# A change to a kernel

A Trainium2 kernel in raw Bass. Each change is traced through the code before it is run; then its result is given, and at the end why.

## The inputs

From the reference program:

~~~python
kernel_name = 'mk_conv_attn_hybrid_d2_conv_nhwc384_0b9d5f'
~~~

The reference program's inputs, by name, type and shape:

~~~text
x: float32 [8, 32, 32, 384]
L0_conv_qkv_w: float32 [384, 1152]
L0_conv_qkv_b: float32 [1152]
L0_conv_proj_w: float32 [384, 384]
L0_conv_proj_b: float32 [384]
L0_conv_rel_pos_h: float32 [63, 64]
L0_conv_rel_pos_w: float32 [63, 64]
L1_attn_Wq: float32 [384, 384]
L1_attn_Wk: float32 [384, 384]
L1_attn_Wv: float32 [384, 384]
L1_attn_Wo: float32 [384, 384]
L1_attn_bo: float32 [384]
L1_ffn_c_fc_1: float32 [1536, 32]
L1_ffn_c_fc_2: float32 [1, 12]
L1_ffn_c_proj_1: float32 [32, 1536]
L1_ffn_c_proj_2: float32 [12, 1]
~~~

## The kernel

This version passes the check below. Parts that the changes do not touch are left out, as marked.

~~~python
from contextlib import ExitStack
import concourse.bass as bass
from concourse import mybir
F32 = mybir.dt.float32
F16 = mybir.dt.float16
BF16 = mybir.dt.bfloat16
ALU = mybir.AluOpType
ACT = mybir.ActivationFunctionType
AX = mybir.AxisListType
P = 128
IMG = 32
T = IMG * IMG
NT = T // P
C = 384
NC_ = C // P
NH = 6
HD = 64
NPAIR = NH // 2
BANK = 512
NREL = 2 * IMG - 1
GC = 12
FF = 1536
NF = FF // P
FA, FB = 32, 12
SCALE = HD ** -0.5
MSCALE = 64.0
MASKED = -1.0e30
BETWEEN = {0: (0, 1), 1: (2,), 3: (3,)}
ROW_AFTER = 5
RING = 4
ROW_LEAD = 3
NORM_STEPS = (9, 23, 27)
LAG = 3
STORES = 32
VW = 2 * HD + 1
def slot(h):
    return (h % 2) * NPAIR + h // 2
def own(h):
    return slice(0, HD) if h % 2 == 0 else slice(HD, P)
def other(h):
    return slice(HD, P) if h % 2 == 0 else slice(0, HD)
def crows(h):
    return slice(0, HD + 1) if h % 2 == 0 else slice(0, P)
def mrow(h):
    return HD if h % 2 == 0 else 0
class Mem:
    def xin_hi(self, c, t0, t1):
        return self.xin[:, t0:t1, c * P:(c + 1) * P].bitcast(F16)[:, :, 0:P]
    def xin_lo(self, c, t0, t1):
        return self.xin[:, t0:t1, c * P:(c + 1) * P].bitcast(F16)[:, :, P:2 * P]
def allocate(nc, ctx, m):
    def sb(name, shape, dt):
        return ctx.enter_context(nc.sbuf_tensor(name, shape, dt))
# ... lines 54 to 82 left out
    m.qb = sb("qb", [P, NH, T], F16)
# ... lines 84 to 101 left out
    m.ps = ctx.enter_context(nc.psum_tensor("ps", [P, 8, BANK], F32))
class Prologue:
    NS = 5
    def __init__(self, nc, ctx, m, d, norm, qkv, stored):
# ... lines 106 to 122 left out
        self.loads = [ctx.enter_context(nc.semaphore(f"const_load{i}")) for i in range(self.NS)]
        names = ("ffn_in", "first_in", "rel_in", "biases_in", "hi_done", "lo_done", "ident_made", "group_made", "anti_made", "bv_made", "ka_made", "made",
                 "filled", "zeroed", "cp_mm", "cp_out", "c1_mm", "c1_hi", "c1_lo", "rel_mm", "rel_out", "rel_hi", "bias_hi", "bias_lo", "const_dve")
        self.s = {n: ctx.enter_context(nc.semaphore(f"const_{n}")) for n in names}
# ... lines 127 to 140 left out
    def weight_high(self, act, i):
        _, hi, _ = self.pieces[i]
        act.wait_ge(self.loads[i % self.NS], 16 * (i // self.NS + 1))
        self.nc.scalar.activation(hi, self.stage[i % self.NS], ACT.Copy).then_inc(self.s["hi_done"], 1)
    def weight_low(self, dve, i):
        _, hi, lo = self.pieces[i]
        dve.wait_ge(self.s["hi_done"], i + 1)
        self.nc.vector.tensor_tensor(lo, self.stage[i % self.NS], hi, ALU.subtract).then_inc(self.s["lo_done"], 1)
    def scalar(self, act):
        nc, m, d, s, norm, qkv = self.nc, self.m, self.d, self.s, self.norm, self.qkv
# ... lines 151 to 177 left out
    def vector(self, dve):
        nc, m, s, norm, qkv = self.nc, self.m, self.s, self.norm, self.qkv
        nc.vector.memset(m.kc[0:HD, NPAIR:NH, :], 0.0).then_inc(s["zeroed"], 1)
        nc.vector.memset(m.qc[0:HD, NPAIR:NH, :], 0.0)
        nc.vector.memset(m.kc[HD:HD + 1, 0:NPAIR, :], MSCALE)
        dve.wait_ge(s["zeroed"], 1)
        nc.vector.memset(m.kc[0:1, NPAIR:NH, :], MSCALE)
        for n in range(2 * NC_):
            dve.wait_ge(norm.s["copied"], norm.s.at("copied", n + 1))
            norm.stats(dve, n, n).then_inc(norm.s["stats"], 1)
            if n % 2 == 1:
# ... lines 189 to 234 left out
    def gpsimd(self, pool):
        nc, m, s, norm, qkv = self.nc, self.m, self.s, self.norm, self.qkv
        count = dict.fromkeys(("filled", "ident_made", "group_made", "anti_made", "bv_made", "ka_made", "made"), 0)
        def done(name):
            count[name] += 1
            pool.wait_ge(s[name], count[name])
        def fill(ap, value, made="filled"):
            nc.gpsimd.memset(ap, value).then_inc(s[made], 1)
            done(made)
        def carve(ap, op, fill_value, base, pattern, mult, made="filled"):
            nc.gpsimd.affine_select(out=ap, in_=ap, compare_op=op, fill=fill_value, base=base, pattern=pattern, channel_multiplier=mult).then_inc(s[made], 1)
            done(made)
# ... lines 247 to 279 left out
        for i in range(NPAIR):
            pool.wait_ge(qkv.s["lo"], qkv.s.at("lo", 2 * i + 2))
            for parity in range(2):
                qkv.turn(pool, 1, i, parity)
        pool.wait_ge(qkv.s["turned_lo"], qkv.s.at("turned_lo", NH))
        pool.wait_ge(s["biases_in"], 16 * 6)
    def tensor(self, pe):
# ... lines 287 to 316 left out
    def ready(self, pe):
        pe.wait_ge(self.s["lo_done"], len(self.pieces))
        pe.wait_ge(self.s["const_dve"], 1)
class Counters:
    def __init__(self, nc, ctx, prefix, **each):
        self.handles = {n: ctx.enter_context(nc.semaphore(f"{prefix}_{n}")) for n in each}
        self.each, self.image = each, 0
    def of(self, image):
        view = Counters.__new__(Counters)
        view.handles, view.each, view.image = self.handles, self.each, image
        return view
    def __getitem__(self, name):
        return self.handles[name]
    def at(self, name, n):
        return self.image * self.each[name] + n
def flat(ap):
    return ap.rearrange("p a b -> p (a b)")
def tiles(ap):
    return ap.rearrange("p (t q) -> p t q", q=P)
class Norm:
    COUNTS = dict(transposed=6, copied=6, stats=6, agg=3, mean_mm=1, mean_out=1, dev=2, dev2=1, var_mm=1, var_eps=1, rstd=1, shift=1,
                  normed=6, hi=6, lo=6)
    def __init__(self, nc, m, s):
        self.nc, self.m, self.s = nc, m, s
        self.mean_g, self.dev, self.tvar, self.veps, self.rstd, self.shift = (m.small[:, i, 0:NC_] for i in range(6))
    def held(self, n):
        return (self.m.hT, self.m.lT)[n % 2][:, NC_ - 1, :].bitcast(F32)
    def unit(self, n):
        c, hf = n // 2, n % 2
        return self.m.xin[:, 4 * hf:4 * hf + 4, c * P:(c + 1) * P]
    def transposes(self, pe, n, bank):
        c, hf = n // 2, n % 2
        for t in range(4 * hf, 4 * hf + 4):
            mm = self.nc.tensor.transpose(self.m.ps[:, bank, (t % 4) * P:(t % 4 + 1) * P], self.m.xin[:, t, c * P:(c + 1) * P], self.m.ident[:, :])
        return mm
    def copy(self, act, n, bank):
        self.nc.scalar.activation(self.unit(n), tiles(self.m.ps[:, bank, :]), ACT.Copy).then_inc(self.s["copied"], 1)
    def stats(self, dve, n, bank):
        return self.nc.vector.bn_stats(self.m.gstats[:, n % 2, :], self.m.ps[:, bank, :])
    def aggregate(self, dve, c):
        self.nc.vector.bn_aggr(self.m.gmv[:, c, :], self.m.gstats[:, :, :]).then_inc(self.s["agg"], 1)
        dve.wait_ge(self.s["agg"], self.s.at("agg", c + 1))
    def average(self, pe, bank, value):
        for i in range(NC_):
            near = [k for k in range(NC_) if abs(k - i) <= 1]
            for k in near:
                mm = self.nc.tensor.matmul(self.m.ps[:, bank, i:i + 1], self.m.group[:, k, i * P:(i + 1) * P], value(k),
                                           start=(k == near[0]), stop=(k == near[-1]))
        return mm
    def means(self, pe, bank):
        pe.wait_ge(self.s["agg"], self.s.at("agg", NC_))
        return self.average(pe, bank, lambda k: self.m.gmv[:, k, 0:1])
    def mean_out(self, dve, bank):
        return self.nc.vector.tensor_copy(self.mean_g, self.m.ps[:, bank, 0:NC_])
    def deviations(self, dve):
        nc, s, m = self.nc, self.s, self.m
        nc.vector.tensor_tensor(self.dev, m.gmv[:, :, 0], self.mean_g, ALU.subtract).then_inc(s["dev"], 1)
        dve.wait_ge(s["dev"], s.at("dev", 1))
        nc.vector.tensor_tensor(self.tvar, self.dev, self.dev, ALU.mult).then_inc(s["dev"], 1)
        dve.wait_ge(s["dev"], s.at("dev", 2))
        nc.vector.tensor_tensor(self.tvar, self.tvar, m.gmv[:, :, 1], ALU.add).then_inc(s["dev2"], 1)
    def variances(self, pe, bank):
        pe.wait_ge(self.s["dev2"], self.s.at("dev2", 1))
        return self.average(pe, bank, lambda k: self.tvar[:, k:k + 1])
    def eps(self, dve, bank):
        return self.nc.vector.tensor_scalar(self.veps, self.m.ps[:, bank, 0:NC_], 1e-5, None, ALU.add)
    def root(self, pool):
        self.nc.gpsimd.tensor_tensor(self.rstd, self.veps, self.m.minus_half[:, 0:NC_], ALU.pow).then_inc(self.s["rstd"], 1)
    def shifts(self, dve):
        dve.wait_ge(self.s["rstd"], self.s.at("rstd", 1))
        self.nc.vector.scalar_tensor_tensor(self.shift, self.mean_g, -1.0, self.rstd, ALU.mult, ALU.mult).then_inc(self.s["shift"], 1)
    def normalise(self, act, n):
        c, s = n // 2, self.s
        if n == 0:
            act.wait_ge(s["shift"], s.at("shift", 1))
        if n >= 2:
            act.wait_ge(s["lo"], s.at("lo", n - 1))
        self.nc.scalar.activation(tiles(self.held(n)), self.unit(n), ACT.Identity, scale=self.rstd[:, c:c + 1],
                                  bias=self.shift[:, c:c + 1]).then_inc(s["normed"], 1)
    def high(self, act, n):
        c, hf = n // 2, n % 2
        act.wait_ge(self.s["normed"], self.s.at("normed", n + 1))
        self.nc.scalar.activation(self.m.xin_hi(c, 4 * hf, 4 * hf + 4), tiles(self.held(n)), ACT.Copy).then_inc(self.s["hi"], 1)
    def low(self, pool, n):
        c, hf = n // 2, n % 2
        half = slice(4 * hf, 4 * hf + 4)
        pool.wait_ge(self.s["hi"], self.s.at("hi", n + 1))
        self.nc.gpsimd.tensor_tensor(self.m.xin_lo(c, 4 * hf, 4 * hf + 4), tiles(self.held(n)), self.m.xin_hi(c, 4 * hf, 4 * hf + 4),
                                     ALU.subtract).then_inc(self.s["lo"], 1)
class FirstNorm(Norm):
    COUNTS = dict(Norm.COUNTS, lo=3, lo_dve=3)
    def held(self, n):
        return (self.m.hT, self.m.lT)[n % 2][:, n // 2, :].bitcast(F32)
    def low_wait(self, eng, n):
        name = "lo" if n % 2 == 0 else "lo_dve"
        eng.wait_ge(self.s[name], self.s.at(name, n // 2 + 1))
    def normalise_dve(self, dve, n):
        c = n // 2
        self.nc.vector.tensor_scalar(tiles(self.held(n)), self.unit(n), self.rstd[:, c:c + 1], self.shift[:, c:c + 1],
                                     ALU.mult, ALU.add).then_inc(self.s["normed"], 1)
    def low(self, pool, n):
        self.subtract(pool, self.nc.gpsimd, n, "lo")
    def low_dve(self, dve, n):
        self.subtract(dve, self.nc.vector, n, "lo_dve")
    def subtract(self, eng, engine, n, name):
        c, hf = n // 2, n % 2
        half = slice(4 * hf, 4 * hf + 4)
        eng.wait_ge(self.s["hi"], self.s.at("hi", n + 1))
        engine.tensor_tensor(self.m.xin_lo(c, 4 * hf, 4 * hf + 4), tiles(self.held(n)), self.m.xin_hi(c, 4 * hf, 4 * hf + 4),
                             ALU.subtract).then_inc(self.s[name], 1)
    def ready(self, pe, c):
        for n in (2 * c, 2 * c + 1):
            self.low_wait(pe, n)
class Projections:
    COUNTS = (dict(mm=6, hi=12, lo=12, turned_hi=6, turned_lo=6, rel_mm=4, rel_hi=16, rel_lo=16, v_mm=8, v32=8, v_lo=8), dict(mm=6, hi=12, lo=12, v_mm=8, v32=8, v_lo=8))
    def __init__(self, nc, m, layer, s):
        self.nc, self.m, self.layer, self.s = nc, m, layer, s
        self.wh, self.wl = m.wqkv_hi[layer], m.wqkv_lo[layer]
        self.ka = m.ka0 if layer == 0 else m.qb
        self.copied = None
        self.order = (0, 1, 2, 3, 4, 5) if layer == 0 else (0, 3, 1, 4, 2, 5)
        self.bank = (4, 6, 2, 4, 2, 4) if layer == 0 else (0, 2, 4, 6, 0, 2)
        self.before = (0, 0, 0, 2, 6, 8) if layer == 0 else (0, 0, 0, 0, 2, 4)
    def high(self, k, t0, t1):
        return self.m.xin_hi(k, t0, t1) if self.layer == 0 else self.m.hT[:, k, t0 * P:t1 * P]
    def low(self, k, t0, t1):
        return self.m.xin_lo(k, t0, t1) if self.layer == 0 else self.m.lT[:, k, t0 * P:t1 * P]
    def out2(self, i):
        return flat(self.m.ps[:, self.bank[i]:self.bank[i] + 2, :])
    def pair_products(self, pe, i, input_ready=None, part=(0, 2 * 3 * NC_), channel_ready=None):
        nc, m, s = self.nc, self.m, self.s
        if self.before[i] and part[0] == 0:
            pe.wait_ge(s["lo"], s.at("lo", self.before[i]))
        steps = [(w, x, k) for k in range(NC_) for w, x in ((self.wh, self.high), (self.wh, self.low), (self.wl, self.high))]
        if input_ready is None:
            order = [(n, j) for n in range(len(steps)) for j in range(2)]
        else:
            order = [(n, j) for j in range(2) for n in range(len(steps))]
        for n, j in order[part[0]:part[1]]:
            w, x, k = steps[n]
            if input_ready is not None and n % 3 == 0:
                input_ready(pe, j, k)
            if channel_ready is not None and n % 3 == 0 and j == 0:
                channel_ready(pe, k)
            mm = nc.tensor.matmul(m.ps[:, self.bank[i] + j, :], w[:, k, self.order[i] * P:(self.order[i] + 1) * P], x(k, 4 * j, 4 * j + 4),
                                  start=(n == 0), stop=(n == len(steps) - 1))
        if part[1] == len(order):
            mm.then_inc(s["mm"], 1)
    def fill(self, pe, begin, end):
        each = 2 * 3 * NC_
        for i in range(begin // each, (end - 1) // each + 1):
            self.pair_products(pe, i, part=(max(begin - i * each, 0), min(end - i * each, each)))
    def pair_high(self, act, i, heads=(0, 1)):
        nc, m, s = self.nc, self.m, self.s
        act.wait_ge(s["mm"], s.at("mm", i + 1))
        f = self.order[i]
        for e in heads:
            h = 2 * (f % NPAIR) + e
            dst = m.qa if f < NPAIR else self.ka
            if self.layer == 0:
                nc.scalar.activation(dst[own(h), slot(h), :], self.out2(i)[own(h), :], ACT.Identity, bias=m.bqk[own(h), f:f + 1]).then_inc(s["hi"], 1)
            else:
                nc.scalar.activation(dst[own(h), slot(h), :], self.out2(i)[own(h), :], ACT.Copy).then_inc(s["hi"], 1)
    def pair_low(self, dve, i, heads=(0, 1)):
        nc, m, s, layer = self.nc, self.m, self.s, self.layer
        f = self.order[i]
        for e in heads:
            h = 2 * (f % NPAIR) + e
            is_q = f < NPAIR
            src = m.qa if is_q else self.ka
            if layer == 0:
                dst = m.qb[own(h), slot(h), :] if is_q else m.kc[own(h), slot(h), :]
            else:
                dst = m.qa[other(h), slot(h), :] if is_q else m.kc[own(h), slot(h), :]
            dve.wait_ge(s["hi"], s.at("hi", 2 * i + e + 1))
            if layer == 0:
                last = nc.vector.scalar_tensor_tensor(dst, self.out2(i)[own(h), :], m.bqk[own(h), f:f + 1], src[own(h), slot(h), :],
                                                      ALU.add, ALU.subtract)
            else:
                last = nc.vector.tensor_tensor(dst, self.out2(i)[own(h), :], src[own(h), slot(h), :], ALU.subtract)
            if is_q and self.copied is None:
                last = nc.vector.tensor_copy(m.qc[own(h), slot(h), :], src[own(h), slot(h), :])
            elif layer == 1:
                last = nc.vector.tensor_copy(self.ka[other(h), slot(h), :], src[own(h), slot(h), :])
            last.then_inc(s["lo"], 1)
    def copy_queries(self, sp, p):
        m, s = self.m, self.s
        sp.wait_ge(s["hi"], s.at("hi", 2 * p + 2))
        for h in (2 * p, 2 * p + 1):
            sp.dma_start(m.qc[own(h), slot(h), :], m.qa[own(h), slot(h), :]).then_inc(self.copied["queries"], 16)
    def turned(self, part, p, parity):
        src, dst = ((self.m.qa, self.m.hT), (self.m.qb, self.m.lT))[part]
        rows = own(parity)
        return (dst[rows, p, :].rearrange("p (w h) -> p w h", w=IMG),
                src[rows, parity * NPAIR + p, :].rearrange("p (h w) -> p w h", h=IMG))
    def turn(self, pool, part, p, parity):
        dst, src = self.turned(part, p, parity)
        self.nc.gpsimd.tensor_scalar(dst, src, 1.0, 0.0, ALU.mult, ALU.add).then_inc(self.s[("turned_hi", "turned_lo")[part]], 1)
    def turn_all(self, pool):
        s = self.s
        for p in range(NPAIR):
            pool.wait_ge(s["lo"], s.at("lo", 2 * p + 2))
            for part in range(2):
                for parity in range(2):
                    self.turn(pool, part, p, parity)
        pool.wait_ge(s["turned_lo"], s.at("turned_lo", NH))
    def rel_base(self, parity, axis):
        return (HD if parity == 0 else 0) + IMG * axis
    def rel_out(self, n):
        return self.m.ps[:, 2 * (1 - n % 2):2 * (1 - n % 2) + 2, :].rearrange("p k (i c) -> p (k i) c", c=P)[:, :, 0:NPAIR * IMG]
    def rel_products(self, pe, n):
        nc, m, s = self.nc, self.m, self.s
        if n >= 2:
            pe.wait_ge(s["rel_lo"], s.at("rel_lo", 4 * (n - 1)))
        if n == 0:
            pe.wait_ge(s["turned_hi"], s.at("turned_hi", NH))
            pe.wait_ge(s["turned_lo"], s.at("turned_lo", NH))
        for i in range(8):
            pos = 8 * n + i
            t0 = IMG - 1 - pos
            terms = ((m.rel_hi, m.qa, m.hT), (m.rel_hi, m.qb, m.lT), (m.rel_lo, m.qa, m.hT))
            for k, (r, q, turned) in enumerate(terms):
                for parity, axis in ((0, 0), (1, 0), (0, 1), (1, 1)):
                    rows = own(parity)
                    b = self.rel_base(parity, axis)
                    o = self.rel_out(n)[b:b + IMG, i, :].rearrange("p (s w) -> p s w", s=NPAIR)
                    x = q[rows, parity * NPAIR:(parity + 1) * NPAIR, :] if axis == 0 else turned[rows, :, :]
                    mm = nc.tensor.matmul(o, r[rows, axis, t0:t0 + IMG], x.rearrange("p s (a b) -> p s a b", a=IMG)[:, :, pos, :],
                                          start=(k == 0), stop=(k == 2), skip_group_check=True)
        mm.then_inc(s["rel_mm"], 1)
    def rel_views(self, r, buf):
        n, parity, axis = r // 4, r // 2 % 2, r % 2
        b = self.rel_base(parity, axis)
        src = self.rel_out(n)[b:b + IMG, :, :].rearrange("p i (s w) -> p i s w", s=NPAIR)
        full = buf[b:b + IMG, parity * NPAIR:(parity + 1) * NPAIR, :].rearrange("p s (h w) -> p s h w", h=IMG)
        if axis == 0:
            return src.rearrange("p i s w -> p s i w"), full[:, :, 8 * n:8 * n + 8, :]
        return src.rearrange("p i s h -> p s h i"), full[:, :, :, 8 * n:8 * n + 8]
    def rel_high(self, act, r):
        act.wait_ge(self.s["rel_mm"], self.s.at("rel_mm", r // 4 + 1))
        src, dst = self.rel_views(r, self.m.qa)
        self.nc.scalar.activation(dst, src, ACT.Copy).then_inc(self.s["rel_hi"], 1)
    def rel_low(self, dve, r):
        dve.wait_ge(self.s["rel_hi"], self.s.at("rel_hi", r + 1))
        src, hi = self.rel_views(r, self.m.qa)
        _, lo = self.rel_views(r, self.m.qb)
        self.nc.vector.tensor_tensor(lo, src, hi, ALU.subtract).then_inc(self.s["rel_lo"], 1)
    def v_products(self, pe, t, channels=range(NC_)):
        nc, m, s = self.nc, self.m, self.s
        if t == 0 and self.layer == 1:
            pe.wait_ge(s["lo"], s.at("lo", 8))
        if t >= 2:
            pe.wait_ge(s["v32"], s.at("v32", t - 1))
        steps = [(x, w, k) for k in range(NC_) for x, w in ((self.high, self.wh), (self.high, self.wl), (self.low, self.wh))]
        for n, (x, w, k) in enumerate(steps):
            if k not in channels:
                continue
            mm = nc.tensor.matmul(m.ps[:, 6 + t % 2, 0:C], flat_tile(x(k, t, t + 1)), w[:, k, 2 * C:3 * C],
                                  start=(n == 0), stop=(self.layer == 1 and n == len(steps) - 1))
        if channels[-1] < NC_ - 1:
            return
        if self.layer == 0:
            mm = nc.tensor.matmul(m.ps[:, 6 + t % 2, 0:C], m.ones16[:, :], m.bv16[:, :], start=False, stop=True)
        mm.then_inc(s["v_mm"], 1)
    def v_high(self, act, t):
        nc, m, s = self.nc, self.m, self.s
        act.wait_ge(s["v_mm"], s.at("v_mm", t + 1))
        nc.scalar.activation(m.v[:, t, :, 0:HD], m.ps[:, 6 + t % 2, 0:C].rearrange("p (h d) -> p h d", d=HD), ACT.Copy)
        nc.scalar.activation(m.o[:, t, :], m.ps[:, 6 + t % 2, 0:C], ACT.Copy).then_inc(s["v32"], 1)
    def v_low(self, pool, t):
        pool.wait_ge(self.s["v32"], self.s.at("v32", t + 1))
        self.nc.gpsimd.tensor_tensor(self.m.v[:, t, :, HD + 1:VW], self.m.o[:, t, :].rearrange("p (h d) -> p h d", d=HD), self.m.v[:, t, :, 0:HD],
                                     ALU.subtract).then_inc(self.s["v_lo"], 1)
def flat_tile(ap):
    return ap if len(ap.shape) == 2 else ap.rearrange("p t q -> p (t q)")
class Attention:
    COUNTS = (dict(scores=48, exp=48, hi=48, pl_dve=24, pl_pool=48, pv=48, use=116, free=116, combined=6, row=96, recip=12,
# ... lines 594 to 596 left out
    def __init__(self, nc, m, layer, s, proj, norm=None, next_in=None):
        self.nc, self.m, self.layer, self.s, self.proj, self.norm_, self.next_in = nc, m, layer, s, proj, norm, next_in
# ... lines 599 to 608 left out
        G = self.NG = len(self.groups)
# ... lines 610 to 642 left out
        self.index = {}
# ... lines 644 to 650 left out
    def even(self, i):
        return i % 2 == 0
    def wait_hi(self, eng, i):
        eng.wait_ge(self.s["hi"], self.s.at("hi", i + 1))
    def wait_lo(self, eng, i):
        eng.wait_ge(self.s["pl_pool"], self.s.at("pl_pool", i + 1))
        if not self.even(i):
            eng.wait_ge(self.s["pl_dve"], self.s.at("pl_dve", i // 2 + 1))
    def cols(self, i):
        hf, _, q0 = self.groups[i % self.NG]
        return (hf + 1) * BANK - q0
    def prologue_part(self, t):
        return self.prologue[self.beside_v[t]:self.beside_v[t + 1]]
    def early(self, i):
        return [u for u in self.uses_at[i][:2] if u[0] == "max" or u == ("row", 0)]
    def late(self, i):
        return self.uses_at[i][len(self.early(i)):]
    def bank(self, u):
        return self.banks[self.index[u]]
# ... lines 670 to 701 left out
    def score_tiles(self, pe, i):
# ... lines 703 to 721 left out
        if i == 0 and self.proj.copied:
            pe.wait_ge(self.proj.copied["queries"], self.proj.copied.at("queries", 16 * NH))
        if g == 0:
            pe.wait_ge(s["row"], s.at("row", 16 * (h + 1)))
# ... lines 726 to 777 left out
    def high_part(self, act, i):
        m, w = self.m, self.cols(i)
        act.wait_ge(self.s["exp"], self.s.at("exp", i + 1))
        if i >= RING:
            act.wait_ge(self.s["pv"], self.s.at("pv", i - RING + 1))
        self.nc.scalar.activation(m.ph[:, i % RING, :, 0:w], m.p32[:, i % RING, :, 0:w], ACT.Copy).then_inc(self.s["hi"], 1)
    def ot_high(self, act, u):
        _, c, hf = u
        act.wait_ge(self.s["use"], self.s.at("use", self.index[u] + 1))
        self.nc.scalar.activation(self.m.hT[:, c, hf * BANK:(hf + 1) * BANK], self.m.ps[:, self.bank(u), :], ACT.Copy).then_inc(self.s["ot_hi"], 1)
    def scalar(self, act):
        nc, m, s = self.nc, self.m, self.s
        for i in range(self.N):
# ... lines 791 to 796 left out
            for u in self.uses_at[i]:
                if u[0] == "ot":
                    self.ot_high(act, u)
                elif u[0] == "unit":
                    act.wait_ge(s["use"], s.at("use", self.index[u] + 1))
                    self.norm_.copy(act, u[1], self.bank(u))
            if i in self.norm_at:
# ... lines 804 to 809 left out
    def release(self, dve, u):
# ... lines 811 to 825 left out
        elif u[0] == "unit":
            n = u[1]
            dve.wait_ge(self.norm_.s["copied"], self.norm_.s.at("copied", n + 1))
            self.norm_.stats(dve, n, bank).then_inc(s["free"], 1)
            if n % 2 == 1:
# ... lines 831 to 846 left out
    def combine(self, dve, h):
        nc, m, s, both = self.nc, self.m, self.s, self.both
        dve.wait_ge(s["free"], s.at("free", self.index[("max", h, self.NTL - 1)] + 1))
        nc.vector.tensor_tensor(m.mxp[:, h % 2, 0, both], m.mxp[:, h % 2, 0, both], m.mxp[:, h % 2, 1, both], ALU.max).then_inc(s["combined"], 1)
    def low_part(self, eng, engine, i, sem, part):
        m, w = self.m, self.cols(i)
        self.wait_hi(eng, i)
        if i >= RING:
            eng.wait_ge(self.s["pv"], self.s.at("pv", i - RING + 1))
        engine.tensor_tensor(m.pl[:, i % RING, part, 0:w], m.p32[:, i % RING, part, 0:w], m.ph[:, i % RING, part, 0:w], ALU.subtract).then_inc(sem, 1)
# ... lines 857 to 885 left out
    def gpsimd(self, pool, beside):
        nc = self.nc
        for i in range(self.N):
            if beside:
                beside(pool, i)
            self.low_part(pool, nc.gpsimd, i, self.s["pl_pool"], slice(0, 2) if self.even(i) else 0)
            if ("variance",) in self.uses_at[i]:
                pool.wait_ge(self.s["free"], self.s.at("free", self.index[("variance",)] + 1))
                self.norm_.root(pool)
            if i in self.norm_at:
                self.norm_.low(pool, self.norm_at[i])
    def row_in(self, sp, h):
        m = self.m
        sp.wait_ge(self.s["free"], self.s.at("free", self.index[("row", h)] + 1))
        sp.dma_start(m.qc[mrow(h):mrow(h) + 1, slot(h), :].rearrange("p (a b) -> p a b", a=NT), m.rowt[:, :]).then_inc(self.s["row"], 16)
    def outputs_ready(self, eng, c, hf):
        eng.wait_ge(self.s["free"], self.s.at("free", self.index[("ot", c, hf)] + 1))
class OutProjection:
    BANKS = (0, 1, 2, 3, 6, 7, 0, 1)
    COUNTS = dict(biased=8, mm=8, added=8, stats=8, mv=8, eps=2, rstd=2, shift=2, normed=8)
    def __init__(self, nc, m, layer, s, attn, x_in=None):
        self.nc, self.m, self.layer, self.s, self.attn, self.x_in = nc, m, layer, s, attn, x_in
    def bias(self, pool, t):
        m = self.m
        self.nc.gpsimd.tensor_tensor(m.x[:, t, :], m.x[:, t, :], m.bo[self.layer][:, :].unsqueeze(1).broadcast_to([P, t.stop - t.start, C]),
                                     ALU.add).then_inc(self.s["biased"], t.stop - t.start)
    def bias_tiles(self, pool, i):
        if i == 3:
            pool.wait_ge(self.x_in, 16 * (self.s.image + 1))
        if i % 4 == 3 and i // 4 < NT:
            self.bias(pool, slice(i // 4, i // 4 + 1))
    def products(self, pe, t, channels):
        nc, m, a = self.nc, self.m, self.attn
        steps = [(x, w, k) for k in channels for x, w in ((m.hT, m.wo_hi[self.layer]), (m.hT, m.wo_lo[self.layer]), (m.lT, m.wo_hi[self.layer]))]
        if channels[0] == 0:
# ... lines 921 to 923 left out
            elif t < 6:
                pe.wait_ge(a.s["out"], a.s.at("out", 2 * NH))
            else:
                pe.wait_ge(self.s["added"], self.s.at("added", t - 5))
# ... lines 928 to 934 left out
    def between(self, pe):
        def work(step):
            for t in BETWEEN.get(step, ()):
                self.products(pe, t, range(NC_ - 1))
        return work
    def rest(self, pe):
        for t in range(NT):
            self.products(pe, t, [NC_ - 1] if t < 4 else range(NC_))
    def add(self, dve, t):
        nc, m, s = self.nc, self.m, self.s
        if t == 0:
            dve.wait_ge(s["biased"], s.at("biased", NT))
        dve.wait_ge(s["mm"], s.at("mm", t + 1))
        nc.vector.tensor_tensor(m.x[:, t, :], m.ps[:, self.BANKS[t], 0:C], m.x[:, t, :], ALU.add).then_inc(s["added"], 1)
    def statistics(self, dve, t):
        dve.wait_ge(self.s["added"], self.s.at("added", t + 1))
        self.nc.vector.bn_stats(self.m.stats[:, t, :], self.m.x[:, t, :]).then_inc(self.s["stats"], 1)
    def aggregate(self, dve, t):
        dve.wait_ge(self.s["stats"], self.s.at("stats", t + 1))
        self.nc.vector.bn_aggr(self.m.mv[:, t, :], self.m.stats[:, t, :]).then_inc(self.s["mv"], 1)
    def eps(self, dve, hf):
        dve.wait_ge(self.s["mv"], self.s.at("mv", 4 * (hf + 1)))
        t = slice(4 * hf, 4 * hf + 4)
        self.nc.vector.tensor_scalar(self.m.ln[:, 0, t], self.m.mv[:, t, 1], 1e-5, None, ALU.add).then_inc(self.s["eps"], 1)
    def root(self, pool, hf):
        t = slice(4 * hf, 4 * hf + 4)
        pool.wait_ge(self.s["eps"], self.s.at("eps", hf + 1))
        self.nc.gpsimd.tensor_tensor(self.m.ln[:, 1, t], self.m.ln[:, 0, t], self.m.minus_half[:, t], ALU.pow).then_inc(self.s["rstd"], 1)
    def shift(self, dve, hf):
        t = slice(4 * hf, 4 * hf + 4)
        dve.wait_ge(self.s["rstd"], self.s.at("rstd", hf + 1))
        self.nc.vector.scalar_tensor_tensor(self.m.ln[:, 2, t], self.m.mv[:, t, 0], -1.0, self.m.ln[:, 1, t], ALU.mult, ALU.mult).then_inc(self.s["shift"], 1)
    def norm(self, act, t, dst):
        act.wait_ge(self.s["shift"], self.s.at("shift", t // 4 + 1))
        self.nc.scalar.activation(dst[:, t, :], self.m.x[:, t, :], ACT.Identity, scale=self.m.ln[:, 1, t:t + 1],
                                  bias=self.m.ln[:, 2, t:t + 1]).then_inc(self.s["normed"], 1)
# ... lines 971 to 983 left out
    def gpsimd(self, pool):
        for hf in range(2):
            self.root(pool, hf)
class LayerNorm:
    BANKS = ((4, 5, 2), (3, 6, 7))
    COUNTS = dict(transposed=6, hi=6, lo=6)
    def __init__(self, nc, m, s, proj):
        self.nc, self.m, self.s, self.proj = nc, m, s, proj
    def tensor(self, pe, hf):
        m = self.m
        for c in range(NC_):
            if hf == 0 and c == 2:
                pe.wait_ge(self.proj.s["added"], self.proj.s.at("added", 3))
            for t in range(4 * hf, 4 * hf + 4):
                pe.wait_ge(self.proj.s["normed"], self.proj.s.at("normed", t + 1))
                mm = self.nc.tensor.transpose(m.ps[:, self.BANKS[hf][c], (t % 4) * P:(t % 4 + 1) * P], m.o[:, t, c * P:(c + 1) * P], m.ident[:, :])
            mm.then_inc(self.s["transposed"], 1)
    def high(self, act, hf, c):
        act.wait_ge(self.s["transposed"], self.s.at("transposed", 3 * hf + c + 1))
        self.nc.scalar.activation(self.m.hT[:, c, hf * BANK:(hf + 1) * BANK], self.m.ps[:, self.BANKS[hf][c], :], ACT.Copy).then_inc(self.s["hi"], 1)
    def scalar(self, act):
        for t in range(4):
            self.proj.norm(act, t, self.m.o)
        for c in range(NC_):
            self.high(act, 0, c)
        for t in range(4, NT):
            self.proj.norm(act, t, self.m.o)
        for c in range(NC_):
            self.high(act, 1, c)
    def low(self, dve, hf, c):
        half = slice(hf * BANK, (hf + 1) * BANK)
        dve.wait_ge(self.s["hi"], self.s.at("hi", 3 * hf + c + 1))
        self.nc.vector.tensor_tensor(self.m.lT[:, c, half], self.m.ps[:, self.BANKS[hf][c], :], self.m.hT[:, c, half], ALU.subtract).then_inc(self.s["lo"], 1)
    def vector(self, dve):
        for hf in range(2):
            for c in range(NC_):
                self.low(dve, hf, c)
    def ready(self, pe, j, k):
        pe.wait_ge(self.s["lo"], self.s.at("lo", 3 * j + k + 1))
class FeedForward:
    NHID = RING
    PAIRS = NF // 2
    BANKS = (6, 0)
    COUNTS = dict(scaled=8, summed=8, offset=2, x2=8, x2_t=2, x2_hi=4, x2_lo=2, up=12, act=12, each=6, o2=2, spread=2, widened=4, added=8)
    def __init__(self, nc, m, s, proj):
        self.nc, self.m, self.s, self.proj = nc, m, s, proj
        self.scaled = m.o
        self.x2 = m.ph[:, 0, 0, :].bitcast(F32).rearrange("p (t a) -> p t a", t=NT)
        self.stack = flat(m.ph[0:3 * FA, 1, :, :])
        self.o2 = flat(m.pl[:, 0:2, :, :].rearrange("p r a b -> p r (a b)")).bitcast(F32)
    def scale(self, pool, t):
        pool.wait_ge(self.proj.s["added"], self.proj.s.at("added", t + 1))
        self.nc.gpsimd.tensor_tensor(self.scaled[:, t, :].rearrange("p (a b) -> p a b", b=FB), self.m.x[:, t, :].rearrange("p (a b) -> p a b", b=FB),
                                     self.m.cf2[:, :].unsqueeze(1).broadcast_to([P, FA, FB]), ALU.mult).then_inc(self.s["scaled"], 1)
    def sum(self, dve, t):
        dve.wait_ge(self.s["scaled"], self.s.at("scaled", t + 1))
        self.nc.vector.reduce_sum(self.x2[:, t, :], self.scaled[:, t, :].rearrange("p (a b) -> p a b", b=FB), AX.X).then_inc(self.s["summed"], 1)
    def norm(self, dve, hf):
        nc, m, s = self.nc, self.m, self.s
        half = slice(4 * hf, 4 * hf + 4)
        self.proj.shift(dve, hf)
        dve.wait_ge(self.proj.s["shift"], self.proj.s.at("shift", hf + 1))
        nc.vector.tensor_scalar(m.ln[:, 2, half], m.ln[:, 2, half], m.f2sum[:, 0:1], None, ALU.mult).then_inc(s["offset"], 1)
        dve.wait_ge(s["summed"], s.at("summed", 4 * (hf + 1)))
        dve.wait_ge(s["offset"], s.at("offset", hf + 1))
        for t in range(4 * hf, 4 * hf + 4):
            nc.vector.tensor_scalar(self.x2[:, t, :], self.x2[:, t, :], m.ln[:, 1, t:t + 1], m.ln[:, 2, t:t + 1], ALU.mult, ALU.add).then_inc(s["x2"], 1)
# ... lines 1051 to 1067 left out
    def x2_transposes(self, pe, hf):
        for t in range(4 * hf, 4 * hf + 4):
            pe.wait_ge(self.s["x2"], self.s.at("x2", t + 1))
            mm = self.nc.tensor.transpose(self.m.ps[0:FA, hf, (t % 4) * P:(t % 4 + 1) * P], self.x2[:, t, :], self.m.ident[:, :])
        mm.then_inc(self.s["x2_t"], 1)
    def x2_high(self, act, hf):
        half = slice(hf * BANK, (hf + 1) * BANK)
        act.wait_ge(self.s["x2_t"], self.s.at("x2_t", hf + 1))
        self.nc.scalar.activation(self.stack[0:FA, half], self.m.ps[0:FA, hf, :], ACT.Copy).then_inc(self.s["x2_hi"], 1)
        act.wait_ge(self.s["x2_hi"], self.s.at("x2_hi", 2 * hf + 1))
        self.nc.scalar.activation(self.stack[2 * FA:3 * FA, half], self.stack[0:FA, half], ACT.Copy).then_inc(self.s["x2_hi"], 1)
    def x2_low(self, dve, hf):
        half = slice(hf * BANK, (hf + 1) * BANK)
        dve.wait_ge(self.s["x2_hi"], self.s.at("x2_hi", 2 * hf + 1))
        self.nc.vector.tensor_tensor(self.stack[FA:2 * FA, half], self.m.ps[0:FA, hf, :], self.stack[0:FA, half], ALU.subtract).then_inc(self.s["x2_lo"], 1)
    def up(self, pe, i):
        m, s = self.m, self.s
        hf, f = i // self.PAIRS, 2 * (i % self.PAIRS)
        if i == 0:
            pe.wait_ge(s["x2_lo"], s.at("x2_lo", 2))
            pe.wait_ge(s["x2_hi"], s.at("x2_hi", 4))
        else:
            pe.wait_ge(s["act"], s.at("act", i))
        for j in range(2):
            mm = self.nc.tensor.matmul(m.ps[:, j, :], m.c1[:, (f + j) * P:(f + j + 1) * P], self.stack[:, hf * BANK:(hf + 1) * BANK],
                                       start=True, stop=True)
        mm.then_inc(s["up"], 1)
    def table(self, act):
        self.nc.scalar.activation(self.m.idle[:, :], self.m.f2sum[:, :], ACT.Gelu)
    def gelu(self, act, i):
        act.wait_ge(self.s["up"], self.s.at("up", i + 1))
        if i >= self.NHID and i % 2 == 0:
            act.wait_ge(self.s["each"], self.s.at("each", (i - self.NHID) // 2 + 1))
        self.nc.scalar.activation(self.m.p32[:, i % self.NHID, :, :], self.m.ps[:, 0:2, :], ACT.Gelu).then_inc(self.s["act"], 1)
    def down(self, pe, n):
        m, s = self.m, self.s
        hf, f = 2 * n // self.PAIRS, 4 * n % NF
        pe.wait_ge(s["act"], s.at("act", 2 * n + 2))
        for q in range(4):
            mm = self.nc.tensor.matmul(m.ps[q * FA:(q + 1) * FA, 6 + hf, :], m.cp[:, f + q, :], m.p32[:, (2 * n + q // 2) % self.NHID, q % 2, :],
                                       start=(f == 0), stop=(f == NF - 4), skip_group_check=True)
        mm.then_inc(s["each"], 1)
    def o2_out(self, dve, hf):
        dve.wait_ge(self.s["each"], self.s.at("each", self.PAIRS // 2 * (hf + 1)))
        self.nc.vector.tensor_copy(self.o2[:, hf * BANK:(hf + 1) * BANK], self.m.ps[:, 6 + hf, :]).then_inc(self.s["o2"], 1)
    def spread(self, pe, hf):
        pe.wait_ge(self.s["o2"], self.s.at("o2", hf + 1))
        if hf == 1:
            pe.wait_ge(self.s["act"], self.s.at("act", 2 * self.PAIRS))
        for t in range(4 * hf, 4 * hf + 4):
            mm = self.nc.tensor.matmul(self.m.ps[:, self.BANKS[hf], t % 4 * FA:(t % 4 + 1) * FA], self.o2[:, t * P:(t + 1) * P], self.m.spread[:, :], start=True, stop=True)
        mm.then_inc(self.s["spread"], 1)
    def widened(self, n):
        buf = self.m.ph if n % 2 == 0 else self.m.pl
        return flat(buf[:, 2:4, :, :].rearrange("p r a b -> p r (a b)")).bitcast(F32)[:, 0:2 * C].rearrange("p (t a b) -> p t a b", t=2, b=FB)
    def widen(self, dve, n):
        hf, t = n // 2, 2 * (n % 2)
        dve.wait_ge(self.s["spread"], self.s.at("spread", hf + 1))
        if hf == 1:
            dve.wait_ge(self.s["added"], self.s.at("added", 2 * (n - 1)))
        y = self.m.ps[:, self.BANKS[hf], t * FA:(t + 2) * FA].rearrange("p (t a) -> p t a", a=FA)
        self.nc.vector.tensor_tensor(self.widened(n), y.unsqueeze(3).broadcast_to([P, 2, FA, FB]),
                                     self.m.cp2[:, :].unsqueeze(1).unsqueeze(1).broadcast_to([P, 2, FA, FB]), ALU.mult).then_inc(self.s["widened"], 1)
    def add(self, pool, n):
        pool.wait_ge(self.s["widened"], self.s.at("widened", n + 1))
        x = self.m.x[:, 2 * n:2 * n + 2, :]
        self.nc.gpsimd.tensor_tensor(x, self.widened(n).rearrange("p t a b -> p t (a b)"), x, ALU.add).then_inc(self.s["added"], 2)
    def store(self, sp, out_ap, stored):
        for hf in range(2):
            t = slice(4 * hf, 4 * hf + 4)
            sp.wait_ge(self.s["added"], self.s.at("added", 4 * (hf + 1)))
            sp.dma_start(out_ap[:, t, :], self.m.x[:, t, :]).then_inc(stored, 16)
class Dram:
    pass
class Image:
    pass
def build(nc, x, qkv_w, qkv_b, proj_w, proj_b, rel_h, rel_w, wq, wk, wv, wo, bo, c_fc_1, c_fc_2, c_proj_1, c_proj_2, out):
    d = Dram()
    d.qkv_w, d.qkv_b, d.proj_w, d.proj_b, d.rel_h, d.rel_w = qkv_w, qkv_b, proj_w, proj_b, rel_h, rel_w
    d.wq, d.wk, d.wv, d.wo, d.bo = wq, wk, wv, wo, bo
    d.c_fc_1, d.c_fc_2, d.c_proj_1, d.c_proj_2 = c_fc_1, c_fc_2, c_proj_1, c_proj_2
    images = x.shape[0]
    d.x_tiles = x.rearrange("b h w c -> b (h w) c").rearrange("b (t p) c -> b p t c", p=P)
    out_tiles = out.rearrange("b h w c -> b (h w) c").rearrange("b (t p) c -> b p t c", p=P)
    with ExitStack() as ctx:
        m = Mem()
        allocate(nc, ctx, m)
        stored = ctx.enter_context(nc.semaphore("stored"))
        x_in = ctx.enter_context(nc.semaphore("x_in"))
        next_in = ctx.enter_context(nc.semaphore("next_in"))
        first_s = Counters(nc, ctx, "first", **FirstNorm.COUNTS)
        norm_s = Counters(nc, ctx, "gn", **Norm.COUNTS)
        qkv0_s, qkv1_s = (Counters(nc, ctx, f"qkv{n}", **Projections.COUNTS[n]) for n in range(2))
        attn0_s, attn1_s = (Counters(nc, ctx, f"attn{n}", **Attention.COUNTS[n]) for n in range(2))
        proj0_s, proj1_s = (Counters(nc, ctx, f"proj{n}", **OutProjection.COUNTS) for n in range(2))
        ln_s = Counters(nc, ctx, "ln", **LayerNorm.COUNTS)
        ff_s = Counters(nc, ctx, "ff", **FeedForward.COUNTS)
        copies_s = Counters(nc, ctx, "copies", queries=16 * NH)
        work = []
        for b in range(images):
            w = Image()
            w.norm = Norm(nc, m, norm_s.of(b - 1)) if b else FirstNorm(nc, m, first_s)
            w.qkv0 = Projections(nc, m, 0, qkv0_s.of(b))
            if b:
                w.qkv0.copied = copies_s.of(b - 1)
            if b == 0:
                w.qkv0.bank, w.qkv0.before = (6, 4, 2, 0, 4, 2), (0, 0, 0, 0, 4, 6)
            w.with_v = ((0,), (1,), (2,), (3,), (), (), (), ()) if b else ((), (), (0,), (1,), (2,), (3,), (), ())
            work.append(w)
        for b, w in enumerate(work):
            w.next = work[b + 1] if b + 1 < images else None
            w.attn0 = Attention(nc, m, 0, attn0_s.of(b), w.qkv0, w.next.norm if w.next else None, next_in)
            w.proj0 = OutProjection(nc, m, 0, proj0_s.of(b), w.attn0, x_in)
            w.ln = LayerNorm(nc, m, ln_s.of(b), w.proj0)
            w.qkv1 = Projections(nc, m, 1, qkv1_s.of(b))
            w.attn1 = Attention(nc, m, 1, attn1_s.of(b), w.qkv1)
            w.proj1 = OutProjection(nc, m, 1, proj1_s.of(b), w.attn1)
            w.ff = FeedForward(nc, m, ff_s.of(b), w.proj1)
        prologue = Prologue(nc, ctx, m, d, work[0].norm, work[0].qkv0, stored)
        REL_ORDER = list(range(16))
        RELS = 16
        PAIRS = 2 * NPAIR
        EACH = 6 * NC_
        FILL = (0, 5, 5, 5, 5, 5, 5, 5, 5, 5, 5, 4)
        HIGHS = (1, 2, 4, 5, 8, 9, 11, 11)
        SPREADS = (7, 8, 9, 10)
        SECOND = 10
        def tensor(pe, w, before):
            qkv0, attn0, proj0, ln, qkv1, attn1, proj1, ff = w.qkv0, w.attn0, w.proj0, w.ln, w.qkv1, w.attn1, w.proj1, w.ff
            for t in range(NT - 1):
                if not before or t > 0:
                    qkv0.v_products(pe, t)
                for n in w.with_v[t]:
                    if n == 0:
                        pe.wait_ge(qkv0.s["lo"], qkv0.s.at("lo", 2 * PAIRS))
                    if before and n == 1:
                        pe.wait_ge(before.ff.s["widened"], before.ff.s.at("widened", 4))
                    qkv0.rel_products(pe, n)
                if t == 5 and not before:
                    prologue.ready(pe)
                if t == 5:
                    pe.wait_ge(qkv0.s["rel_lo"], qkv0.s.at("rel_lo", RELS - 2))
                for u in attn0.prologue_part(t):
                    attn0.use(pe, u)
            def beside_row():
                qkv0.v_products(pe, NT - 1)
                pe.wait_ge(qkv0.s["rel_lo"], qkv0.s.at("rel_lo", RELS))
            attn0.tensor(pe, proj0.between(pe), beside_row)
            proj0.rest(pe)
            ln.tensor(pe, 0)
            qkv1.pair_products(pe, 0, ln.ready, (0, EACH // 2))
            ln.tensor(pe, 1)
            qkv1.pair_products(pe, 1, ln.ready, (0, EACH // 2))
            for i in range(2):
                qkv1.pair_products(pe, i, ln.ready, (EACH // 2, EACH))
            for i in range(2, PAIRS):
                qkv1.pair_products(pe, i)
            for t in range(NT):
                qkv1.v_products(pe, t)
                if t == 3:
                    pe.wait_ge(qkv1.s["lo"], qkv1.s.at("lo", 2 * PAIRS))
                for u in attn1.prologue_part(t):
                    attn1.use(pe, u)
# ... lines 1231 to 1245 left out
            for i in range(2 * ff.PAIRS):
                ff.up(pe, i)
                if FILL[i] and w.next:
                    after.fill(pe, 3 * EACH + sum(FILL[:i]), 3 * EACH + sum(FILL[:i + 1]))
                if i >= 3 and i % 2 == 1:
                    if i == 3 and w.next:
                        pe.wait_ge(after.s["lo"], after.s.at("lo", 4))
                    ff.down(pe, i // 2 - 1)
# ... lines 1254 to 1262 left out
        def scalar(act, w):
            qkv0, attn0, ln, qkv1, attn1, ff = w.qkv0, w.attn0, w.ln, w.qkv1, w.attn1, w.ff
            for t in range(NT):
                qkv0.v_high(act, t)
# ... lines 1267 to 1273 left out
            for t in range(NT):
                qkv1.v_high(act, t)
            attn1.scalar(act)
            ff.table(act)
# ... lines 1278 to 1283 left out
            for i in range(2 * ff.PAIRS):
                ff.gelu(act, i)
                for n in range(len(HIGHS)):
                    if HIGHS[n] == i and w.next:
                        w.next.qkv0.pair_high(act, 2 + n // 2, (n % 2,))
        def vector(dve, w):
            qkv0, attn0, proj0, ln, qkv1, attn1, ff = w.qkv0, w.attn0, w.proj0, w.ln, w.qkv1, w.attn1, w.ff
            for r in REL_ORDER[:-2]:
                qkv0.rel_low(dve, r)
            for u in attn0.prologue:
                attn0.release(dve, u)
            def after_row():
                for r in REL_ORDER[-2:]:
                    qkv0.rel_low(dve, r)
# ... lines 1298 to 1300 left out
            for i in range(PAIRS):
                qkv1.pair_low(dve, i)
            for u in attn1.prologue:
                attn1.release(dve, u)
            attn1.vector(dve)
            ff.input(dve)
            def low(i, heads=(0, 1)):
                if w.next:
                    w.next.qkv0.pair_low(dve, i, heads)
# ... lines 1310 to 1314 left out
            ff.o2_out(dve, 0)
            low(4, (0,))
            ff.widen(dve, 0)
            ff.widen(dve, 1)
            low(4, (1,))
            low(5, (0,))
            ff.o2_out(dve, 1)
            low(5, (1,))
            ff.widen(dve, 2)
            ff.widen(dve, 3)
        def gpsimd(pool, w):
            qkv0, attn0, proj0, qkv1, attn1, proj1, ff = w.qkv0, w.attn0, w.proj0, w.qkv1, w.attn1, w.proj1, w.ff
            for t in range(NT):
                qkv0.v_low(pool, t)
            attn0.gpsimd(pool, proj0.bias_tiles)
            proj0.gpsimd(pool)
            pool.wait_ge(proj0.s["normed"], proj0.s.at("normed", NT))
            proj1.bias(pool, slice(0, NT))
            for t in range(NT):
                qkv1.v_low(pool, t)
            attn1.gpsimd(pool, None)
            for t in range(NT):
                ff.scale(pool, t)
                if t == 4:
                    proj1.root(pool, 0)
            proj1.root(pool, 1)
            if w.next:
                w.next.qkv0.turn_all(pool)
            for n in range(4):
                ff.add(pool, n)
        def sync(sp, b, w):
            sp.wait_ge(stored, (b + 1) * STORES)
            sp.dma_start(m.x[:, :, :], d.x_tiles[b]).then_inc(x_in, 16)
            w.attn0.row_in(sp, 0)
            if w.next:
                sp.wait_ge(w.qkv0.s["v_mm"], w.qkv0.s.at("v_mm", NT))
                sp.dma_start(m.xin[:, :, :], d.x_tiles[b + 1]).then_inc(next_in, 16)
            for h in range(1, NH):
                w.attn0.row_in(sp, h)
            for h in range(NH):
                w.attn1.row_in(sp, h)
            if w.next:
                for p in range(NPAIR):
                    w.next.qkv0.copy_queries(sp, p)
            w.ff.store(sp, out_tiles[b], stored)
        with nc.Block() as block:
            @block.tensor
            def _(pe):
                prologue.tensor(pe)
                for b, w in enumerate(work):
                    tensor(pe, w, work[b - 1] if b else None)
            @block.scalar
            def _(act):
                prologue.scalar(act)
                for w in work:
                    scalar(act, w)
            @block.vector
            def _(dve):
                prologue.vector(dve)
                for w in work:
                    vector(dve, w)
            @block.gpsimd
            def _(pool):
                prologue.gpsimd(pool)
                for w in work:
                    gpsimd(pool, w)
            @block.sync
            def _(sp):
                prologue.sync(sp)
                for b, w in enumerate(work):
                    sync(sp, b, w)
                sp.wait_ge(stored, (images + 1) * STORES)
_INS = ['x', 'L0_conv_qkv_w', 'L0_conv_qkv_b', 'L0_conv_proj_w', 'L0_conv_proj_b', 'L0_conv_rel_pos_h', 'L0_conv_rel_pos_w',
        'L1_attn_Wq', 'L1_attn_Wk', 'L1_attn_Wv', 'L1_attn_Wo', 'L1_attn_bo', 'L1_ffn_c_fc_1', 'L1_ffn_c_fc_2', 'L1_ffn_c_proj_1',
        'L1_ffn_c_proj_2']
def kernel(**inputs):
    import numpy as _np
    import concourse.bacc as _bacc
    from concourse import mybir as _mybir
# ... lines 1394 to 1396 left out
    for name in _INS:
        a = _np.ascontiguousarray(inputs[name])
        arrays[f"in_{name}"] = a
        args.append(nc.dram_tensor(f"in_{name}", a.shape, _mybir.dt.from_np(a.dtype), kind="ExternalInput").ap())
    args.append(nc.dram_tensor("out", inputs["x"].shape, _mybir.dt.float32, kind="ExternalOutput").ap())
# ... lines 1402 to 1404 left out
~~~

## The check

Each version is built for the chip and then run in the instruction-level simulator with its race detector on. The run must end, and the outputs must be finite and agree with the reference within bounds. A version can fail by a data race, a semaphore race, a deadlock, NaN or inf, wrong values, a read of memory that it has not written, or a refusal by the build. The simulator fills memory that was never written with NaN and refuses most reads of bytes that still belong to an earlier tile.

## Change 1, to the kernel above

~~~diff
--- before.py
+++ after.py
@@ -501,7 +501,7 @@
             last.then_inc(s["lo"], 1)
     def copy_queries(self, sp, p):
         m, s = self.m, self.s
-        sp.wait_ge(s["hi"], s.at("hi", 2 * p + 2))
+        sp.wait_ge(s["hi"], s.at("hi", 2 * self.order.index(p) + 2))
         for h in (2 * p, 2 * p + 1):
             sp.dma_start(m.qc[own(h), slot(h), :], m.qa[own(h), slot(h), :]).then_inc(self.copied["queries"], 16)
     def turned(self, part, p, parity):
@@ -1162,6 +1162,7 @@
         proj0_s, proj1_s = (Counters(nc, ctx, f"proj{n}", **OutProjection.COUNTS) for n in range(2))
         ln_s = Counters(nc, ctx, "ln", **LayerNorm.COUNTS)
         ff_s = Counters(nc, ctx, "ff", **FeedForward.COUNTS)
+        copies1_s = Counters(nc, ctx, "copies1", queries=16 * NH)
         copies_s = Counters(nc, ctx, "copies", queries=16 * NH)
         work = []
         for b in range(images):
@@ -1180,6 +1181,7 @@
             w.proj0 = OutProjection(nc, m, 0, proj0_s.of(b), w.attn0, x_in)
             w.ln = LayerNorm(nc, m, ln_s.of(b), w.proj0)
             w.qkv1 = Projections(nc, m, 1, qkv1_s.of(b))
+            w.qkv1.copied = copies1_s.of(b)
             w.attn1 = Attention(nc, m, 1, attn1_s.of(b), w.qkv1)
             w.proj1 = OutProjection(nc, m, 1, proj1_s.of(b), w.attn1)
             w.ff = FeedForward(nc, m, ff_s.of(b), w.proj1)
@@ -1351,6 +1353,8 @@
                 sp.dma_start(m.xin[:, :, :], d.x_tiles[b + 1]).then_inc(next_in, 16)
             for h in range(1, NH):
                 w.attn0.row_in(sp, h)
+            for p in range(NPAIR):
+                w.qkv1.copy_queries(sp, p)
             for h in range(NH):
                 w.attn1.row_in(sp, h)
             if w.next:
~~~

### Trace

1. The diff, hunk by hunk.
   - `copy_queries`: the wait becomes `2 * self.order.index(p) + 2` on `hi`; the DMAs (`qa` to `qc`) are unchanged.
   - `build`: a semaphore `copies1_queries` is added, 96 per image.
   - `w.qkv1.copied = copies1_s.of(b)`: this switches every `copied` test in layer 1, in `pair_low` and `score_tiles`.
   - `sync`: three `copy_queries` calls (six DMAs) go between attn0's and attn1's row DMAs.

2. Does the altered wait name the right pair? In layer 0 the order is (0,1,2,3,4,5), so index(p) = p and the waits stay 2, 4, 6. In layer 1 the order is (0,3,1,4,2,5). p = 0, 1, 2 gives index 0, 2, 4 and waits 2, 6, 10. `pair_high` increments `hi` twice per pair, so hi = 6 means pair i=2 (f=1, heads 2 and 3) is done. ACT is a strict FIFO, so the sources are written.

3. Can the DMAs overwrite `qc` while attn0 reads it? hi of qkv1 follows mm of qkv1, which the PE issues after attn0's products. The Trainium skill's TensorE page says matmuls complete in program order, so those reads are over. Row DMAs touch partition 64 (even heads) or 0 (odd heads); `own(h)` is 0–63 or 64–127, so the two are disjoint.

4. Does the reader wait for the DMAs? `score_tiles` waits at i == 0 for `copied.at("queries", 16 * NH)`: 96 for image 0, 192 for image 1. Six DMAs of 16 give 96, a full total, so partial counts of several DMAs cannot satisfy it early. The `use` body is left out, so whether a "max" use reads `qc` earlier is not shown.

5. Can SP block itself? It reaches the new waits after attn0's rows. hi = 10 needs PE, ACT and DVE work of qkv1, and attn1's first row DMA is later on SP. No printed line of that work waits on a later SP instruction, so no cycle appears. The printed lists plus one semaphore stay under the 256 on the core, of which some are reserved.

6. What does `pair_low` do now for a layer-1 query? The lines are `if is_q and self.copied is None:` then `elif layer == 1:`. With `copied` set, the first is false and the second is true. So for f=0 the DVE runs `tensor_copy(self.ka[other(h), slot(h), :], src[own(h), slot(h), :])`, with `self.ka = m.qb` and `src = m.qa`. The query copy is not removed; it is redirected into the key buffer.

7. Which bytes are those? i=0, head 0: `qb[64:128, 0, :]` receives query highs and lo becomes 1. Head 1: `qb[0:64, 3, :]`, lo = 2. i=1 (f=3): head 0 copies `qb[0:64, 0, :]` into `qb[64:128, 0, :]`, the same bytes, and head 1 likewise. Pairs i=2/i=3 and i=4/i=5 repeat this on slots 1, 4 and 2, 5. ACT's `pair_high` for keys writes `qb[own]`, the other half, so it does not overlap.

8. Would values be wrong? In program order the key copy comes last, and readers await lo = 8 in `v_products` at t == 0 and lo = 12 before the prologue part at t == 3. If DVE writes land in order, `qb` ends with keys. Lo counts are unchanged at two per pair. Finite values would therefore agree.

9. Is the first write ordered before the second? The key copy of i=1 waits `hi` at 3, which needs mm = 2. `before` for layer 1 is (0,0,0,0,2,4), so products of i=1 do not wait on `lo`. No wait on lo ≥ 1 leads to the second copy. For i=3, `before` is 0 against query copies at lo = 5 and 6; for i=5, the wait is lo ≥ 4 against query copies at lo = 9 and 10. Every pair is ordered by the DVE queue alone.

10. Is queue order enough? The VectorE page warns that the DRAIN is no data-visibility fence between consecutive operations; it measures read-after-write, and the Trainium skill does not say how write-after-write is judged. The kernel supplies evidence: in `Prologue.vector` the memset of `kc[0:HD, NPAIR:NH]` increments `zeroed`, two other memsets follow, and `dve.wait_ge(s["zeroed"], 1)` precedes the overlapping memset of `kc[0:1, ...]`. That is a same-engine double write guarded by a semaphore despite intervening instructions. The new double write has no such guard.

11. The DMA path itself holds by steps 2 to 5. The fault to expect first is the unguarded DVE double write on `qb`, at `qb[64:128, 0, :]` between i=0 and i=1. If the detector accepts queue order, the values survive and the version passes; a race report is the likelier forecast.

Verdict before the run: it fails with a data race (chance of passing: 33 in 100).

### Result

The version failed with a data race.

~~~text
RaceCondition: Single-core race (core 0)
WRITE(qb) without proper synchronization with prior op WRITE(qb) which is DVE instruction #295, but this WRITE is only synchronized with DVE instructions through #293.
Prior Instruction I-41059 : DVE TensorCopy out=[dt.float16@qb_set+393216:[[6144, 64], [1, 1024]]] in=[dt.float16@qa_set:[[6144, 64], [1, 1024]]]  update:S[qkv1_lo]++1
Current Instruction I-41065 : DVE TensorCopy out=[dt.float16@qb_set+393216:[[6144, 64], [1, 1024]]] in=[dt.float16@qb_set:[[6144, 64], [1, 1024]]]  update:S[qkv1_lo]++1
~~~

## Trying a fix

Steps 6, 7 and 9 found it: instruction I-41059, counting `qkv1_lo`, is the redirected query copy, from `qa`; I-41065 is the key copy over the same half of `qb`. The repair must restrict the `elif` to keys, removing the unwanted write instead of ordering it.

~~~diff
--- before.py
+++ after.py
@@ -497,5 +497,5 @@
             if is_q and self.copied is None:
                 last = nc.vector.tensor_copy(m.qc[own(h), slot(h), :], src[own(h), slot(h), :])
-            elif layer == 1:
+            elif layer == 1 and not is_q:
                 last = nc.vector.tensor_copy(self.ka[other(h), slot(h), :], src[own(h), slot(h), :])
             last.then_inc(s["lo"], 1)
~~~

A layer-1 query now runs only the subtract, which carries the `lo` increment, so `lo` still reaches 12 and each `qb` half is copied once, from keys. The six DMAs fill `qc` behind `hi`, and `score_tiles` waits for all 96. The remaining risk is a left-out reader of `qc` that waits only for `lo`; layer 0 of later images already uses the DMA path, so this is unlikely. Chance of passing: 88 in 100.

The patched version passed the check.

The pass bears out the cause, the narrowed `elif` and, in the simulator, the DMA path; the patched version was not run on a chip. For the check the patch cures the fault, removing the stray write, and gives up nothing of the change. "each `qb` half is copied once" is too wide: the DVE copies only `other(h)`, while `pair_high` writes `own(h)`. The altered wait in `copy_queries` was never tested alone.

## Why change 1 failed

The deciding rule comes from the message: under this checker, queue order alone does not order two DVE writes of the same bytes. Before the change, `copied` was None in layer 1, so query copies went to `qc` and only the key copy wrote `qb[other(h)]`.

By the code and the pages, a chip would not be harmed (not run). Three DVE instructions stand between the writes. By the model on the Trainium skill's VectorE page, the subtract before the second copy is held, since its SBUF input starts in quadrant 0 after a read from quadrant 2, so earlier Vector work has finished.

On a chip. Only the checker objects to this; by the code and the pages no harm to the result on a chip follows (not run).

The trace in hindsight. The verdict was right: a data race. Steps 6 and 7 decided it, by following the query into `elif layer == 1:` and naming the bytes that both copies write. Step 9 correctly found no wait on `lo` between them: the second copy waits for `hi` at 2·1+0+1 = 3, and `before` is 0 at i=1.

Step 10 left open whether queue order suffices; the result settles that for this checker. Its guide, the `zeroed` wait in `Prologue.vector`, was sound. Step 4 left open the `use` body, and step 5 argued from the printed lines alone. The pass of the patched version supports the DMA path in the simulator. The trace named no second fault, and none showed.

To carry over. When a change makes an `if` branch false to move a copy elsewhere, check which `elif` the old case now enters and what it writes. Two DVE writes of the same bytes need a semaphore wait or an explicit drain between them under this checker, even on one queue.
